# A change to a kernel

A Trainium2 kernel in Tile for eight cores. Each change is traced through the code before it is run; then its result is given, and at the end why.

## The inputs

From the reference program:

~~~python
kernel_name = 'mk_seq_preln_d1_jaxref_r8_71cda4'
~~~

The reference program's inputs, by name, type and shape, before any split over the cores:

~~~text
L0_attn_x: bfloat16 [16, 256, 128]
L0_attn_w_q: bfloat16 [16, 128]
L0_attn_b_q: bfloat16 [16]
L0_attn_w_k: bfloat16 [16, 128]
L0_attn_b_k: bfloat16 [16]
L0_ffn_Wqkv: bfloat16 [6, 128, 3072]
L0_ffn_q_scale: bfloat16 [6, 64]
L0_ffn_k_scale: bfloat16 [6, 64]
L0_ffn_Wo: bfloat16 [6, 1024, 128]
L0_ffn_ln_g: bfloat16 [6, 128]
L0_ffn_ln_b: bfloat16 [6, 128]
L0_ffn_W1: bfloat16 [6, 128, 682]
L0_ffn_b1: bfloat16 [6, 682]
L0_ffn_W2: bfloat16 [6, 341, 128]
L0_ffn_b2: bfloat16 [6, 128]
~~~

## The kernel

This version passes the check below.

~~~python
import numpy as np
import ml_dtypes
import concourse.bass as bass
import concourse.tile as tile
from concourse import mybir
F32 = mybir.dt.float32
BF = mybir.dt.bfloat16
ALU = mybir.AluOpType
ACTF = mybir.ActivationFunctionType
PSUM = bass.MemoryType.PSUM
DEPTH, H, D, DIM, N = 6, 16, 64, 128, 256
INNER = 341
NLE = "natural_log_exp_and_others"
SH = 24.0 * float(np.log(2.0))
def input_shard_spec():
    return {"L0_attn_x": (("core_a", "core_b", "hbm"), None, None)}
def _consts():
    c = np.zeros((128, 128 + 128 + 4 + 288 + 384 + 1024 + 128), np.float32)
    o = 0
    c[:, 0:128] = np.eye(128)
    c[:, 128:256] = 1.0 / 128
    for p in range(128):
        c[p, 256 + p // 32] = 1.0
    o = 260
    s = np.arange(128)[:, None]
    t = np.arange(160)[None, :]
    ok = (t >= s) & (t <= s + 32)
    c[:, o : o + 160] = np.where(ok, 0.0, -1e30)
    c[:, o + 160 : o + 288] = np.where(ok[:, :128], 0.0, -1e30)
    o += 288
    t = np.arange(256)[None, :]
    c[:, o : o + 256] = np.where(t >= s, 0.0, -1e30)
    c[:, o + 256 : o + 384] = np.where(t[:, :128] >= s, 0.0, -1e30)
    o += 384
    half = np.arange(0, D, 2, dtype=np.float32)
    inv = (1.0 / 10000.0 ** (half / D)).astype(np.float32)
    tt = np.arange(N, dtype=np.float32)
    fr = (tt[:, None] * inv[None, :]).astype(np.float64)
    base = ((half + 0.4 * D) / (1.4 * D)).astype(np.float64)
    power = (tt - N // 2) / 16.0
    sc = base[None, :] ** power[:, None]
    tabs = [np.cos(fr) * sc, np.sin(fr) * sc, np.cos(fr) / sc, np.sin(fr) / sc]
    for i, tb in enumerate(tabs):
        c[:, o + i * 256 : o + (i + 1) * 256] = np.tile(tb.T, (4, 1))
    c[:, 1956:2084] = np.eye(128) - 1.0 / 128
    return c.astype(ml_dtypes.bfloat16)
DEBUG = False
LAT = 0.07
BON = 5.0
ACT_LOAD = 1.3
class Buf:
    def __init__(self, tag):
        self.tag, self.slot, self.tile, self.left, self.free_at = tag, None, None, 0, 0.0
    def __getitem__(self, k):
        return self.tile[k]
class Op:
    def __init__(self, engs, emit, kind, name):
        self.engs, self.emit, self.kind, self.name = engs, emit, kind, name
        self.preds, self.succs, self.uses = set(), set(), []
        self.fin = None
class Plan:
    def __init__(self, slots):
        self.ops, self.lastw, self.readers = [], {}, {}
        self.slots = slots
        self.bias = 0.0
    def op(self, engs, emit, r=(), w=(), kind=None, name="", bonus=0.0):
        o = Op(engs, emit, kind, name)
        o.bonus = bonus + self.bias
        keys_r, keys_w = list(r), list(w)
        for k in keys_r:
            if k in self.lastw:
                o.preds.add(self.lastw[k])
        for k in keys_w:
            if k in self.lastw:
                o.preds.add(self.lastw[k])
            for x in self.readers.get(k, ()):
                o.preds.add(x)
        for k in keys_r + keys_w:
            b = k[0] if isinstance(k, tuple) else k
            if isinstance(b, Buf):
                if b not in o.uses:
                    o.uses.append(b)
                    b.left += 1
        for k in keys_r:
            self.readers.setdefault(k, []).append(o)
        for k in keys_w:
            self.lastw[k] = o
            self.readers[k] = []
        o.preds.discard(o)
        for p in o.preds:
            p.succs.add(o)
        self.ops.append(o)
        return o
    def run(self, engines, load_nle, dma):
        for o in reversed(self.ops):
            c = min(c for _, c in o.engs)
            o.prio = c + max([LAT + s.prio for s in o.succs], default=0.0)
        for o in self.ops:
            o.prio += o.bonus
        free = {e: 0.0 for e in engines}
        slot_free = {t: [0.0] * len(v) for t, v in self.slots.items()}
        npred = {o: len(o.preds) for o in self.ops}
        avail = {o: 0.0 for o in self.ops}
        ready = [o for o in self.ops if not npred[o]]
        aset, gel = "nle", 0
        end = 0.0
        busy = {e: 0.0 for e in engines}
        self.log = []
        while ready:
            best = None
            for o in ready:
                t = avail[o]
                ok = True
                for b in o.uses:
                    if b.slot is not None:
                        continue
                    s = [x for x in slot_free[b.tag] if x is not None]
                    if not s:
                        ok = False
                        break
                    t = max(t, min(s))
                if not ok:
                    continue
                for e, c in o.engs:
                    pen = 0.0
                    st = t if e == "DMA" else max(t, free[e])
                    if e == "ACT" and o.kind == "nle" and aset == "gelu":
                        st = max(t, free[e] + ACT_LOAD)
                        pen = 2.0 if gel % 3 else 0.0
                    elif e == "ACT" and o.kind == "gelu" and aset == "nle":
                        st = max(t, free[e] + ACT_LOAD)
                    k = (st + pen, -o.prio)
                    if best is None or k < best[0]:
                        best = (k, o, e, c, st)
            assert best is not None, (
                [o.name for o in ready],
                {t: sum(x is None for x in v) for t, v in slot_free.items()},
            )
            _, o, e, c, st = best
            if e == "ACT" and o.kind == "nle" and aset == "gelu":
                load_nle()
                aset = "nle"
            elif e == "ACT" and o.kind == "gelu":
                aset = "gelu"
                gel += 1
            for b in o.uses:
                if b.slot is not None:
                    continue
                fr = slot_free[b.tag]
                b.slot = min((i for i in range(len(fr)) if fr[i] is not None and fr[i] <= st + 1e-9), key=lambda i: fr[i])
                fr[b.slot] = None
                b.tile = self.slots[b.tag][b.slot]
            if e == "DMA":
                if o.emit is not None:
                    o.emit(dma)
            else:
                o.emit(engines[e])
                free[e] = st + c
                busy[e] += c
            fin = st + c
            self.log.append((st, c, e, o.name))
            end = max(end, fin)
            for b in o.uses:
                b.left -= 1
                b.free_at = max(b.free_at, fin + LAT)
                if b.left == 0:
                    slot_free[b.tag][b.slot] = b.free_at
            ready.remove(o)
            for s in o.succs:
                npred[s] -= 1
                avail[s] = max(avail[s], fin + LAT)
                if npred[s] == 0:
                    ready.append(s)
        assert not any(npred.values())
        self.end, self.busy = end, busy
def kernel(tc, ins, outs):
    nc = tc.nc
    out = outs[0]
    cd = nc.inline_tensor(_consts(), name="consts0")
    import contextlib
    with contextlib.ExitStack() as es:
        cp = es.enter_context(tc.tile_pool(name="const", bufs=1))
        pp = es.enter_context(tc.tile_pool(name="psum", bufs=1, space=PSUM))
        banks = [pp.tile([128, 512], F32, name=f"bank{i}") for i in range(4)]
        simt = pp.tile([128, 4, 512], F32, name="simt")
        def slots(tag, n, shape, dt=BF):
            return [cp.tile(shape, dt, name=f"{tag}{i}") for i in range(n)]
        SL = {
            "m": banks,
            "sim": [simt],
            "xs": slots("xs", 4, [128, 256]),
            "qk": slots("qk", 4, [128, 2, 2, 256]),
            "sq": slots("sq", 6, [128, 2, 2, 256]),
            "m1": slots("m1", 10, [128, 2, 2, 256]),
            "m2": slots("m2", 3, [128, 2, 2, 256]),
            "va": slots("va", 3, [128, 2, 16, 65]),
            "rl": slots("rl", 4, [128, 32], F32),
            "rb": slots("rb", 4, [128, 32]),
            "rx": slots("rx", 8, [128, 2, 2, 4, 32]),
            "qr": slots("qr", 3, [128, 2, 2, 256]),
            "pe": slots("pe", 3, [128, 4, 288]),
            "osb": slots("osb", 4, [128, 2, 4, 64]),
            "oT": slots("oT", 2, [128, 8, 256]),
            "xq": slots("xq", 2, [128, 256]),
            "rlf": slots("rlf", 2, [128, 256], F32),
            "rsf": slots("rsf", 2, [128, 256]),
            "xnf": slots("xnf", 2, [128, 256]),
            "ge": slots("ge", 3, [128, 256]),
            "hT": slots("hT", 2, [128, 3, 256]),
            "xn0": slots("xn0", 2, [128, 2, 129]),
            "xnT": slots("xnT", 2, [128, 256]),
            "qk0": slots("qk0", 2, [16, 2, 256]),
            "pe0": slots("pe0", 2, [128, 384]),
            "sm": slots("sm", 8, [128, 16], F32),
            "wq": slots("wq", 3, [128, 2, 2, 16, 32]),
            "wv": slots("wv", 3, [128, 1024]),
            "wo": slots("wo", 3, [128, 8, 128]),
            "w1": slots("w1", 3, [128, 2 * INNER]),
            "w2": slots("w2", 3, [128, 3, 128]),
            "T1": slots("T1", 2, [128, 2, 2, 256]),
            "T2": slots("T2", 2, [128, 2, 2, 256]),
            "w1g": slots("w1g", 2, [128, 2 * INNER]),
            "y0": slots("y0", 2, [128, 128], F32),
        }
        Pl = Plan(SL)
        op = Pl.op
        ENG = {"ACT": nc.scalar, "DVE": nc.vector, "POOL": nc.gpsimd, "PE": nc.tensor}
        def f32v(b, shape):
            t = b.tile
            n = int(np.prod(shape[1:]))
            v = t[0 : shape[0], 0:n]
            if len(shape) == 2:
                return v
            names = "abcdef"[: len(shape) - 1]
            return v.rearrange("p (" + " ".join(names) + ") -> p " + " ".join(names), **{k: s for k, s in zip(names, shape[1:])})
        def bfv(b, shape):
            n = int(np.prod(shape[1:]))
            v = b.tile[:].bitcast(BF)[0 : shape[0], 0:n]
            if len(shape) == 2:
                return v
            names = "abcdef"[: len(shape) - 1]
            return v.rearrange("p (" + " ".join(names) + ") -> p " + " ".join(names), **{k: s for k, s in zip(names, shape[1:])})
        def tt2(n):
            return [("DVE", (66 + n / 2) / 960)]
        def tt1(n):
            return [("DVE", (62 + n) / 960)]
        def actp(n, ap=0):
            return [("ACT", (61 + n) / 1200 + 0.093 * ap)]
        def acts(n, ap=0):
            return [("ACT", (112 + n) / 1200 + 0.093 * ap)]
        def mm(cnt, n):
            return [("PE", cnt * max(0.03, n / 1950.0))]
        def pool2(n):
            return [("POOL", 0.07 + 0.002 * n)]
        def pool1(n):
            return [("POOL", 0.07 + 0.00083 * n)]
        def load(name, t, cost, *pairs, eng=None):
            for dst, src in pairs:
                (eng or nc.sync).dma_start(out=dst, in_=src)
            op([("DMA", cost)], None, w=[name])
        x = cp.tile([128, 4, 128], BF, name="x")
        cs = cp.tile([128, 2084], BF, name="cs")
        wqk = cp.tile([32, 128], BF, name="wqk")
        bqk = cp.tile([16, 2], BF, name="bqk")
        scn = cp.tile([12, 64], BF, name="scn")
        lnn = cp.tile([18, 128], BF, name="lnn")
        b1n = cp.tile([6, 2 * INNER], BF, name="b1n")
        load("x", x, 2.5, (x[:], ins["L0_attn_x"][:, :, :].rearrange("b (c p) d -> p (b c) d", p=128)))
        load("cs", cs, 3.5, (cs[:], cd[:, :]))
        load("wqk", wqk, 3.0, (wqk[0:16, :], ins["L0_attn_w_q"][:, :]), (wqk[16:32, :], ins["L0_attn_w_k"][:, :]), eng=nc.scalar)
        load(
            "bqk", bqk, 4.0,
            (bqk[:, 0:1], ins["L0_attn_b_q"][:].rearrange("(p o) -> p o", o=1)),
            (bqk[:, 1:2], ins["L0_attn_b_k"][:].rearrange("(p o) -> p o", o=1)),
            eng=nc.scalar,
        )
        load("scn", scn, 4.5, (scn[0:6, :], ins["L0_ffn_q_scale"][:, :]), (scn[6:12, :], ins["L0_ffn_k_scale"][:, :]), eng=nc.gpsimd)
        load(
            "lnn", lnn, 5.5,
            (lnn[0:6, :], ins["L0_ffn_ln_g"][:, :]),
            (lnn[6:12, :], ins["L0_ffn_ln_b"][:, :]),
            (lnn[12:18, :], ins["L0_ffn_b2"][:, :]),
            eng=nc.gpsimd,
        )
        load("b1n", b1n, 6.0, (b1n[:], ins["L0_ffn_b1"][:, :]), eng=nc.gpsimd)
        def load_w(l):
            wq, wv, wo, w1, w2 = (Buf(t) for t in ("wq", "wv", "wo", "w1", "w2"))
            src = ins["L0_ffn_Wqkv"][l, :, 0:2048].rearrange("p (q h a d) -> p q a h d", q=2, h=16, a=2)
            c0 = 8.0 if l == 0 else 14.0
            def lq(E):
                for q in range(2):
                    for a in range(2):
                        E.dma_start(out=wq[:, q, a, :, :], in_=src[:, q, a, :, :])
            op([("DMA", c0)], lq, w=[wq], name=f"ldq{l}")
            op([("DMA", c0 + 1)], lambda E: E.dma_start(out=wv[:], in_=ins["L0_ffn_Wqkv"][l, :, 2048:3072]), w=[wv])
            op(
                [("DMA", c0 + 2)],
                lambda E: E.dma_start(out=wo[:], in_=ins["L0_ffn_Wo"][l, :, :].rearrange("(c p) d -> p c d", p=128)),
                w=[wo],
            )
            op([("DMA", c0 + 3)], lambda E: E.dma_start(out=w1[:], in_=ins["L0_ffn_W1"][l, :, :]), w=[w1])
            def l2(E):
                E.dma_start(out=w2[:, 0:2, :], in_=ins["L0_ffn_W2"][l, 0:256, :].rearrange("(c p) d -> p c d", p=128))
                E.dma_start(out=w2[0:85, 2, :], in_=ins["L0_ffn_W2"][l, 256:341, :])
            op([("DMA", c0 + 4)], l2, w=[w2])
            return wq, wv, wo, w1, w2
        ident = cs[:, 0:128]
        onesm = cs[:, 128:256]
        bones = cs[:, 256:260]
        mask = cs[:, 260:548]
        mask0 = cs[:, 548:932]
        bt = cs[:, 932:1956].rearrange("p (k t) -> p k t", k=4)
        cent = cs[:, 1956:2084]
        identf = cp.tile([128, 128], F32, name="identf")
        epst = cp.tile([128, 2], F32, name="epst")
        yT = cp.tile([128, 2, 257], F32, name="yT")
        x1 = cp.tile([128, 4, 128], F32, name="x1")
        rra = cp.tile([128, DEPTH * 2 * 4 * 2, 4], F32, name="rra")
        rr0 = cp.tile([128, 4], F32, name="rr0")
        mine = cp.tile([128, 2, 256], BF, name="mine")
        op(tt2(64), lambda E: E.tensor_copy(identf[:], ident), r=["cs"], w=["identf"])
        def init(E):
            E.memset(epst[:, 0:1], 1e-5)
            E.memset(epst[:, 1:2], 0.5 * SH)
            for t in SL["xn0"]:
                E.memset(t[:, :, 128:129], 1.0)
            E.memset(yT[:, :, 0:1], 0.0)
        op([("DVE", 0.4)], init, w=["init", "xn0"])
        def initv(E):
            for t in SL["va"]:
                E.memset(t[:, :, :, 64:65], 1.0)
        op([("POOL", 0.4)], initv, w=["init2"])
        def transpose_to(dst, src, n, rk, wk, parts=128):
            pt = Buf("m")
            op(mm(1, n), lambda E: E.transpose(bfv(pt, [parts, n]), src, ident[0:n, 0:n]), r=[rk, "cs"], w=[pt])
            op(tt1(n), lambda E: E.tensor_copy(dst, bfv(pt, [parts, n])), r=[pt], w=[wk])
        wqkT = cp.tile([128, 32], BF, name="wqkT")
        transpose_to(wqkT[:], wqk[:], 32, "wqk", "wqkT")
        bqkf = cp.tile([16, 2], F32, name="bqkf")
        op(tt1(2), lambda E: E.tensor_copy(bqkf[:], bqk[:]), r=["bqk"], w=["bqkf"])
        rep = cp.tile([12, 2, 4, 32], BF, name="rep")
        op(
            tt1(256),
            lambda E: E.tensor_copy(rep[:], scn[:].rearrange("p (a d) -> p a d", a=2).unsqueeze(2).to_broadcast([12, 2, 4, 32])),
            r=["scn"], w=["rep"],
        )
        qsc = cp.tile([128, 2, 12], F32, name="qsc")
        for a in range(2):
            transpose_to(qsc[:, a, :], rep[:, a, :, :].rearrange("p h d -> p (h d)"), 12, "rep", ("qsc", a))
        lnT = cp.tile([128, 18], F32, name="lnT")
        transpose_to(lnT[:], lnn[:], 18, "lnn", "lnT")
        lnTb = cp.tile([128, 18], BF, name="lnTb")
        op(tt1(18), lambda E: E.tensor_copy(lnTb[:], lnT[:]), r=["lnT"], w=["lnTb"])
        b1T = cp.tile([128, 2, 3, 6], F32, name="b1T")
        CH = [(0, 128), (128, 128), (256, 85)]
        for j in range(2):
            for m, (o, n) in enumerate(CH):
                transpose_to(b1T[0:n, j, m, :], b1n[:, j * INNER + o : j * INNER + o + n], 6, "b1n", ("b1T", j, m), parts=n)
        def ln_tok(dst, src, rk, wk):
            sm = Buf("sm")
            st, mv, rs = (lambda: sm[:, 0:6]), (lambda: sm[:, 6:8]), (lambda: sm[:, 8:9])
            def stats(E):
                E.bn_stats(st(), src())
                E.bn_aggr(mv(), st())
            op([("DVE", 0.35)], stats, r=rk, w=[(sm, 0)])
            def rstd(E):
                E.activation(rs(), mv()[:, 1:2], ACTF.Ln, bias=epst[:, 0:1])
                E.activation(rs(), rs(), ACTF.Exp, scale=-0.5)
            op([("ACT", 0.5)], rstd, r=[(sm, 0), "init"], w=[(sm, 1)], kind="nle")
            op(
                tt2(128),
                lambda E: E.tensor_scalar(dst(), src(), mv()[:, 0:1], rs(), op0=ALU.subtract, op1=ALU.mult),
                r=rk + [(sm, 0), (sm, 1)], w=wk,
            )
        def stage0(b):
            xn, xnT, qk0, pe = Buf("xn0"), Buf("xnT"), Buf("qk0"), Buf("pe0")
            for c in range(2):
                ln_tok(lambda c=c: xn[:, c, 0:128], lambda c=c: x[:, 2 * b + c, :], ["x", "xn0"], [(xn, c)])
            pt0 = Buf("m")
            def tr(E):
                for c in range(2):
                    E.transpose(bfv(pt0, [128, 256])[:, c * 128 : c * 128 + 128], xn[:, c, 0:128], ident)
            op(mm(2, 128), tr, r=[(xn, 0), (xn, 1), "cs"], w=[pt0])
            op(tt2(256), lambda E: E.tensor_copy(xnT[:], bfv(pt0, [128, 256])), r=[pt0], w=[xnT])
            pq = Buf("m")
            def proj(E):
                for j in range(2):
                    E.matmul(f32v(pq, [16, 2, 256])[:, j, :], wqkT[:, j * 16 : j * 16 + 16], xnT[:], start=True, stop=True)
            op(mm(2, 256), proj, r=[xnT, "wqkT"], w=[pq])
            def bias(E):
                for j in range(2):
                    E.tensor_scalar(qk0[:, j, :], f32v(pq, [16, 2, 256])[:, j, :], bqkf[:, j : j + 1], None, op0=ALU.add)
            op([("DVE", 0.66)], bias, r=[pq, "bqkf"], w=[qk0])
            pss = Buf("m")
            def sim(E):
                p = f32v(pss, [128, 384])
                E.matmul(p, ident, mask0, start=True, stop=True, skip_group_check=True)
                E.matmul(p[:, 0:256], qk0[:, 1, 0:128], qk0[:, 0, :], start=False, stop=True, skip_group_check=True)
                E.matmul(p[:, 256:384], qk0[:, 1, 128:256], qk0[:, 0, 128:256], start=False, stop=True, skip_group_check=True)
            op(mm(3, 256), sim, r=[qk0, "cs"], w=[pss])
            op(actp(384), lambda E: E.activation(pe[:], f32v(pss, [128, 384]), ACTF.Exp, scale=0.25), r=[pss], w=[pe], kind="nle")
            for c in range(2):
                po = Buf("m")
                def pv(E, c=c, po=po):
                    p = f32v(po, [128, 129])
                    if c == 0:
                        E.matmul(p, pe[:, 0:128], xn[:, 0, :], start=True, stop=True)
                    else:
                        E.matmul(p, pe[:, 128:256], xn[:, 0, :], start=True, stop=False)
                        E.matmul(p, pe[:, 256:384], xn[:, 1, :], start=False, stop=True)
                op(mm(1 + c, 129), pv, r=[pe, (xn, 0), (xn, 1)], w=[po])
                j = 2 * b + c
                def norm(E, j=j, po=po):
                    p = f32v(po, [128, 129])
                    E.reciprocal(rr0[:, j : j + 1], p[:, 128:129])
                    E.scalar_tensor_tensor(x1[:, j, :], p[:, 0:128], rr0[:, j : j + 1], x[:, j, :], op0=ALU.mult, op1=ALU.add)
                op([("DVE", 0.3)], norm, r=[po, "x"], w=[("x1", j)])
                y0 = Buf("y0")
                ln_tok(lambda y0=y0: y0[:], lambda j=j: x1[:, j, :], [("x1", j)], [y0])
                pt = Buf("m")
                op(
                    [("PE", 0.4)],
                    lambda E, pt=pt, y0=y0: E.transpose(f32v(pt, [128, 128]), y0[:], identf[:]),
                    r=[y0, "identf"], w=[pt],
                )
                op(
                    tt1(128),
                    lambda E, pt=pt, c=c: E.tensor_copy(yT[:, b, 1 + c * 128 : 129 + c * 128], f32v(pt, [128, 128])),
                    r=[pt, "init"], w=[("yT", b)] if c else [("yT0", b)],
                )
        def prep_w(l):
            wq, wv, wo, w1, w2 = load_w(l)
            T1, T2 = Buf("T1"), Buf("T2")
            for q in range(2):
                for a in range(2):
                    sc = qsc[:, a, q * 6 + l : q * 6 + l + 1]
                    for k, Tt in enumerate((T1, T2)):
                        op(
                            [("POOL", 0.3), ("DVE", 0.14)],
                            lambda E, k=k, Tt=Tt, q=q, a=a, sc=sc: E.tensor_scalar(
                                Tt[:, q, a, :], bt[:, 2 * q + k, :], sc, -1.0 if (k and a) else 1.0, op0=ALU.mult, op1=ALU.mult
                            ),
                            r=["cs", ("qsc", a)], w=[(Tt, q, a)], name=f"T{l}",
                        )
            w1g = Buf("w1g")
            op(
                [("POOL", 0.65), ("DVE", 0.25)],
                lambda E: E.tensor_scalar(w1g[:], w1[:], lnT[:, l : l + 1], 1.0, op0=ALU.mult, op1=ALU.mult),
                r=["lnT", w1], w=[w1g], name=f"w1g{l}",
            )
            b1e = cp.tile([128, 2, 3], F32, name=f"b1e{l}")
            pb = Buf("m")
            def b1mm(E):
                for j in range(2):
                    for m, (o, n) in enumerate(CH):
                        E.matmul(
                            f32v(pb, [128, 2, 3])[0:n, j, m : m + 1], w1[:, j * INNER + o : j * INNER + o + n], lnTb[:, 6 + l : 7 + l],
                            start=True, stop=True,
                        )
            op(mm(6, 64), b1mm, r=[w1, "lnTb"], w=[pb], name=f"b1mm{l}")
            def b1add(E):
                p = f32v(pb, [128, 2, 3])
                E.tensor_tensor(b1e[:, :, 0:2], p[:, :, 0:2], b1T[:, :, 0:2, l], op=ALU.add)
                E.tensor_tensor(b1e[0:85, :, 2], p[0:85, :, 2], b1T[0:85, :, 2, l], op=ALU.add)
            op([("DVE", 0.14)], b1add, r=[pb] + [("b1T", j, m) for j in range(2) for m in range(3)], w=[("b1e", l)], name=f"b1add{l}")
            return dict(wq=wq, wv=wv, wo=wo, w1=w1g, w2=w2, T1=T1, T2=T2, b1=b1e)
        def shift(b):
            xs = Buf("xs")
            op(
                [("POOL", 0.3)], lambda E: E.tensor_copy(xs[64:128, :], yT[64:128, b, 0:256]),
                r=[("yT", b), ("yT0", b)], w=[(xs, 1)], name=f"shift{b}",
            )
            op(
                [("POOL", 0.3)], lambda E: E.tensor_copy(xs[0:64, :], yT[0:64, b, 1:257]),
                r=[("yT", b), ("yT0", b)], w=[(xs, 0)], name=f"shift{b}",
            )
            return xs
        def layer(l, b, W):
            nm = f"{l}.{b}."
            Pl.bias = bb = BON * (1 - b)
            xs = shift(b)
            X = [(xs, 0), (xs, 1)]
            va = Buf("va")
            m1s, rxs = [], []
            sqs = []
            for g in range(4):
                Pl.bias = bb - 1.5 * g
                qk, sq, m1, m2 = Buf("qk"), Buf("sq"), Buf("m1"), Buf("m2")
                m1s.append(m1)
                sqs.append(sq)
                for q in range(2):
                    pq = Buf("m")
                    def proj(E, g=g, q=q, pq=pq):
                        for a in range(2):
                            E.matmul(
                                f32v(pq, [128, 2, 256])[:, a, :], W["wq"][:, q, a, 4 * g : 4 * g + 4, :].rearrange("p h d -> p (h d)"), xs[:],
                                start=True, stop=True,
                            )
                    op(mm(2, 256), proj, r=X + [W["wq"]], w=[pq], name=nm + f"proj{g}{q}")
                    op(
                        actp(512),
                        lambda E, pq=pq, q=q, qk=qk: E.activation(qk[:, q, :, :], f32v(pq, [128, 2, 256]), ACTF.Copy),
                        r=[pq], w=[(qk, q)], name=nm + f"evac{g}{q}",
                    )
                    op(
                        pool2(512),
                        lambda E, q=q, qk=qk, sq=sq: E.tensor_tensor(sq[:, q, :, :], qk[:, q, :, :], qk[:, q, :, :], op=ALU.mult),
                        r=[(qk, q)], w=[(sq, q)], name=nm + f"sq{g}{q}",
                    )
                fl = lambda t: t[:].rearrange("p q a t -> p (q a t)")
                for k, (mt, Tn) in enumerate(((m1, "T1"), (m2, "T2"))):
                    op(
                        tt2(1024),
                        lambda E, mt=mt, Tn=Tn, qk=qk: E.tensor_tensor(fl(mt), fl(qk), fl(W[Tn]), op=ALU.mult),
                        r=[(qk, 0), (qk, 1)] + [(W[Tn], q, a) for q in range(2) for a in range(2)],
                        w=[(mt, 0), (mt, 1)], name=nm + f"{Tn}{g}",
                    )
                for a in range(2):
                    op(
                        tt2(512),
                        lambda E, a=a, m1=m1, m2=m2: E.tensor_tensor(m1[:, :, a, :], m1[:, :, a, :], m2[:, :, 1 - a, :], op=ALU.add),
                        r=[(m2, 1 - a), (m1, a)], w=[(m1, a)], name=nm + f"add{g}{a}",
                    )
                if g % 2 == 1:
                    gh = g // 2
                    pss = Buf("m")
                    def ssmm(E, gh=gh, pss=pss):
                        p = f32v(pss, [128, 2, 2, 2, 4])
                        for gg in range(2):
                            for c in range(2):
                                for q in range(2):
                                    for a in range(2):
                                        E.matmul(
                                            p[:, gg, c, q, :], sqs[2 * gh + gg][:, q, a, c * 128 : c * 128 + 128], bones,
                                            start=(a == 0), stop=(a == 1),
                                        )
                    op(mm(32, 4), ssmm, r=[(sqs[2 * gh + i], q) for i in range(2) for q in range(2)] + ["cs"], w=[pss], name=nm + f"ss{gh}")
                    rl, rb = Buf("rl"), Buf("rb")
                    op(
                        tt1(32),
                        lambda E, pss=pss, rl=rl: E.tensor_scalar(rl[:], f32v(pss, [128, 32]), 1e-24, None, op0=ALU.max),
                        r=[pss], w=[rl], name=nm + f"max{gh}",
                    )
                    def rsq(E, rl=rl, rb=rb):
                        E.activation(rl[:], rl[:], ACTF.Ln, scale=float(2.0**24))
                        E.activation(rb[:], rl[:], ACTF.Exp, scale=-0.5, bias=epst[:, 1:2])
                    op([("ACT", 0.36)], rsq, r=[rl, "init"], w=[rl, rb], kind="nle", name=nm + f"rsq{gh}")
                    for gg in range(2):
                        rx = Buf("rx")
                        rxs.append(rx)
                        op(
                            pool1(512),
                            lambda E, gg=gg, rx=rx, rb=rb: E.tensor_copy(
                                rx[:].rearrange("p c q h d -> p (c q h) d"),
                                rb[:, 16 * gg : 16 * gg + 16].unsqueeze(2).to_broadcast([128, 16, 32]),
                            ),
                            r=[rb], w=[rx], name=nm + f"rx{2*gh+gg}",
                        )
            Pl.bias = bb
            for g in range(4):
                c, hf = g // 2, g % 2
                pv_ = Buf("m")
                op(
                    mm(1, 512),
                    lambda E, c=c, hf=hf, pv_=pv_: E.matmul(
                        f32v(pv_, [128, 512]), xs[:, c * 128 : c * 128 + 128], W["wv"][:, hf * 512 : hf * 512 + 512], start=True, stop=True
                    ),
                    r=X + [W["wv"]], w=[pv_], name=nm + f"v{g}",
                )
                op(
                    actp(512) + tt1(512),
                    lambda E, c=c, hf=hf, pv_=pv_: (
                        E.activation(va[:, c, hf * 8 : hf * 8 + 8, 0:64], f32v(pv_, [128, 8, 64]), ACTF.Copy)
                        if E is nc.scalar
                        else E.tensor_copy(va[:, c, hf * 8 : hf * 8 + 8, 0:64], f32v(pv_, [128, 8, 64]))
                    ),
                    r=[pv_, "init2"], w=[(va, c, hf)], name=nm + f"vev{g}",
                )
            oT = Buf("oT")
            pw = None
            for g in range(4):
                Pl.bias = bb - 1.5 * g
                pr, qr, sim, pe, osb = Buf("m"), Buf("qr"), Buf("sim"), Buf("pe"), Buf("osb")
                rx, m1 = rxs[g], m1s[g]
                def rtr(E, pr=pr, rx=rx):
                    for q in range(2):
                        for c in range(2):
                            E.transpose(
                                bfv(pr, [128, 2, 256])[:, q, c * 128 : c * 128 + 128], rx[:, c, q, :, :].rearrange("p h d -> p (h d)"), ident
                            )
                op(mm(4, 128), rtr, r=[rx, "cs"], w=[pr], name=nm + f"rtr{g}")
                op(
                    tt2(1024),
                    lambda E, pr=pr, qr=qr, m1=m1: E.tensor_tensor(
                        qr[:], m1[:], bfv(pr, [128, 2, 256]).unsqueeze(2).to_broadcast([128, 2, 2, 256]), op=ALU.mult
                    ),
                    r=[pr, (m1, 0), (m1, 1)], w=[qr], name=nm + f"qr{g}",
                )
                def simf(E, sim=sim, qr=qr):
                    for i in range(4):
                        E.matmul(sim[:, i, 0:288], ident, mask, start=True, stop=True, skip_group_check=True)
                    for kc in range(2):
                        for a in range(2):
                            for i in range(4):
                                r = slice(32 * i, 32 * i + 32)
                                o, n = (0, 160) if kc == 0 else (160, 128)
                                E.matmul(
                                    sim[:, i, o : o + n],
                                    qr[r, 1, a, kc * 128 : kc * 128 + 128],
                                    qr[r, 0, a, kc * 128 : kc * 128 + n],
                                    start=False, stop=True, tile_position=(32 * i, 0), skip_group_check=True,
                                )
                op([("PE", 1.5)], simf, r=[qr, "cs"], w=[sim], name=nm + f"sim{g}")
                op(
                    actp(1152),
                    lambda E, pe=pe, sim=sim: E.activation(pe[:], sim[:, :, 0:288], ACTF.Exp, scale=8.0),
                    r=[sim], w=[pe], kind="nle", name=nm + f"exp{g}",
                )
                for c in range(2):
                    po = Buf("m")
                    def pv(E, g=g, c=c, po=po, pe=pe):
                        p = f32v(po, [128, 4, 65])
                        for i in range(4):
                            lh = pe[:, i, 0:128] if c == 0 else pe[:, i, 160:288]
                            E.matmul(p[:, i, :], lh, va[:, c, 4 * g + i, :], start=(i == 0), stop=True, skip_group_check=True)
                        if c == 1:
                            for i in range(4):
                                E.matmul(p[0:32, i, :], pe[:, i, 128:160], va[:, 0, 4 * g + i, :], start=False, stop=True, skip_group_check=True)
                    op(mm(4 + 4 * c, 80), pv, r=[pe, (va, 0, g // 2)] + ([(va, 1, g // 2)] if c else []), w=[po], name=nm + f"pv{g}{c}")
                    ri = ((l * 2 + b) * 4 + g) * 2 + c
                    def norm(E, c=c, po=po, osb=osb, ri=ri):
                        p = f32v(po, [128, 4, 65])
                        E.reciprocal(rra[:, ri, :], p[:, :, 64])
                        E.tensor_tensor(osb[:, c, :, :], p[:, :, 0:64], rra[:, ri, :].unsqueeze(2).to_broadcast([128, 4, 64]), op=ALU.mult)
                    op([("DVE", 0.41)], norm, r=[po], w=[(osb, c)], name=nm + f"norm{g}{c}")
                pt = Buf("m")
                def otr(E, pt=pt, osb=osb):
                    p = bfv(pt, [128, 2, 256])
                    for k in range(2):
                        for c in range(2):
                            E.transpose(p[:, k, c * 128 : c * 128 + 128], osb[:, c, 2 * k : 2 * k + 2, :].rearrange("p h d -> p (h d)"), ident)
                op(mm(4, 128), otr, r=[(osb, 0), (osb, 1), "cs"], w=[pt], name=nm + f"otr{g}")
                op(
                    actp(512) + tt2(512),
                    lambda E, g=g, pt=pt: (
                        E.activation(oT[:, 2 * g : 2 * g + 2, :], bfv(pt, [128, 2, 256]), ACTF.Copy)
                        if E is nc.scalar
                        else E.tensor_copy(oT[:, 2 * g : 2 * g + 2, :], bfv(pt, [128, 2, 256]))
                    ),
                    r=[pt], w=[(oT, g)], name=nm + f"oev{g}",
                )
            Pl.bias = bb
            pw = Buf("m")
            for part, ks in enumerate((range(0, 6), range(6, 8))):
                def womm(E, ks=ks):
                    for k in ks:
                        E.matmul(f32v(pw, [128, 256]), W["wo"][:, k, :], oT[:, k, :], start=(k == 0), stop=(k == 7))
                op(
                    mm(len(ks), 256), womm, r=[(oT, g) for g in ((0, 1, 2) if part == 0 else (3,))] + [W["wo"]],
                    w=[pw], name=nm + f"wo{part}",
                )
            op(
                tt1(256),
                lambda E: E.tensor_tensor(yT[:, b, 1:257], f32v(pw, [128, 256]), yT[:, b, 1:257], op=ALU.add),
                r=[pw], w=[("yT", b)], name=nm + "res1",
            )
            xs2 = shift(b)
            X2 = [(xs2, 0), (xs2, 1)]
            pc, xq, pvv, rlf, rsf, xnf, hT = Buf("m"), Buf("xq"), Buf("m"), Buf("rlf"), Buf("rsf"), Buf("xnf"), Buf("hT")
            op(mm(1, 256), lambda E: E.matmul(f32v(pc, [128, 256]), cent, xs2[:], start=True, stop=True), r=X2 + ["cs"], w=[pc], name=nm + "cent")
            op(actp(256), lambda E: E.activation(xq[:], f32v(pc, [128, 256]), ACTF.Square), r=[pc], w=[xq], name=nm + "xq")
            op(mm(1, 256), lambda E: E.matmul(f32v(pvv, [128, 256]), onesm, xq[:], start=True, stop=True), r=[xq, "cs"], w=[pvv], name=nm + "var")
            def rstd(E):
                E.activation(rlf[:], f32v(pvv, [128, 256]), ACTF.Ln, bias=epst[:, 0:1])
                E.activation(rsf[:], rlf[:], ACTF.Exp, scale=-0.5)
            op([("ACT", 0.264 + 0.31 + 0.09)], rstd, r=[pvv, "init"], w=[rlf, rsf], kind="nle", name=nm + "rstd")
            op(
                tt1(256), lambda E: E.tensor_tensor(xnf[:], f32v(pc, [128, 256]), rsf[:], op=ALU.mult), r=[pc, rsf], w=[xnf], name=nm + "xn"
            )
            for m, (o, n) in enumerate(CH):
                ph, ge = Buf("m"), Buf("ge")
                def w1mm(E, o=o, n=n, ph=ph):
                    for j in range(2):
                        E.matmul(
                            f32v(ph, [128, 2, 256])[0:n, j, :], W["w1"][:, j * INNER + o : j * INNER + o + n], xnf[:], start=True, stop=True
                        )
                op(mm(2, 256), w1mm, r=[xnf, W["w1"]], w=[ph], name=nm + f"w1_{m}")
                op(
                    actp(256, 1),
                    lambda E, m=m, n=n, ph=ph, ge=ge: E.activation(
                        ge[0:n, :], f32v(ph, [128, 2, 256])[0:n, 1, :], ACTF.Gelu, bias=W["b1"][0:n, 1, m : m + 1]
                    ),
                    r=[ph, ("b1e", l)], w=[ge], kind="gelu", name=nm + f"gelu{m}",
                )
                op(
                    tt1(256),
                    lambda E, m=m, n=n, ph=ph, ge=ge: E.scalar_tensor_tensor(
                        hT[0:n, m, :], f32v(ph, [128, 2, 256])[0:n, 0, :], W["b1"][0:n, 0, m : m + 1], ge[0:n, :], op0=ALU.add, op1=ALU.mult
                    ),
                    r=[ph, ge, ("b1e", l)], w=[(hT, m)], name=nm + f"glu{m}",
                )
            py = Buf("m")
            def w2mm(E):
                for m, (o, n) in enumerate(CH):
                    E.matmul(f32v(py, [128, 256]), W["w2"][0:n, m, :], hT[0:n, m, :], start=(m == 0), stop=(m == 2))
            op(mm(3, 256), w2mm, r=[(hT, m) for m in range(3)] + [W["w2"]], w=[py], name=nm + "w2")
            op(
                tt1(256),
                lambda E: E.scalar_tensor_tensor(
                    yT[:, b, 1:257], f32v(py, [128, 256]), lnT[:, 12 + l : 13 + l], yT[:, b, 1:257], op0=ALU.add, op1=ALU.add
                ),
                r=[py, "lnT"], w=[("yT", b)], name=nm + "res2",
            )
        for b in range(2):
            stage0(b)
        Ws = [prep_w(l) for l in range(DEPTH)]
        for l in range(DEPTH):
            for b in range(2):
                layer(l, b, Ws[l])
        Pl.bias = 0.0
        for b in range(2):
            for c in range(2):
                pt = Buf("m")
                j = 2 * b + c
                op(
                    [("PE", 0.4)],
                    lambda E, pt=pt, b=b, c=c: E.transpose(f32v(pt, [128, 128]), yT[:, b, 1 + c * 128 : 129 + c * 128], identf[:]),
                    r=[("yT", b), ("yT0", b), "identf"], w=[pt],
                )
                op(
                    tt1(128),
                    lambda E, pt=pt, b=b, c=c, j=j: E.tensor_tensor(
                        mine[:, b, c * 128 : c * 128 + 128], f32v(pt, [128, 128]), x1[:, j, :], op=ALU.add
                    ),
                    r=[pt, ("x1", j)], w=[("mine", b, c)],
                )
        ET = mybir.EngineType
        with tc.manual_schedule(engines={ET.Activation, ET.DVE, ET.PE, ET.Pool}):
            nc.scalar.preload_act_table_set(NLE)
            Pl.run(ENG, lambda: nc.scalar.preload_act_table_set(NLE), nc.sync)
        if DEBUG:
            print("model end", Pl.end, Pl.busy)
        every = cp.tile([128, 8, 512], BF, name="every")
        with tc.collective(replica_groups=[list(range(8))], shared_outs=[every[:]], sems=1) as cc:
            (recv,) = cc.sems
            cc.remote_dma_broadcast_einops(every[:], mine[:].rearrange("p b f -> p (b f)"), remote_sem=recv, repeat="R p f -> S p R f")
            cc.wait_inc(recv, 16, acquire=[every[:]])
        for r in range(8):
            eng = nc.sync if r % 2 == 0 else nc.scalar
            eng.dma_start(
                out=out[2 * r : 2 * r + 2, :, :].rearrange("b (c p) d -> p (b c) d", p=128),
                in_=every[:, r, :].rearrange("p (j d) -> p j d", d=128),
            )
~~~

## The check

Each version is built for the chip and then run in the instruction-level simulator with its race detector on. The run must end, and the outputs must be finite and agree with the reference within bounds. A version can fail by a data race, a semaphore race, a deadlock, NaN or inf, wrong values, a read of memory that it has not written, or a refusal by the build. The simulator fills memory that was never written with NaN and refuses most reads of bytes that still belong to an earlier tile. Tile gives a tile its slot at its first write; tiles of one tag take their slots in the order in which the code first writes them, while other ready work may be reordered; a deadlock over slots is found when the kernel is built.

## Change 1, to the kernel above

~~~diff
--- before.py
+++ after.py
@@ -181,13 +181,13 @@
     with contextlib.ExitStack() as es:
         cp = es.enter_context(tc.tile_pool(name="const", bufs=1))
         pp = es.enter_context(tc.tile_pool(name="psum", bufs=1, space=PSUM))
-        banks = [pp.tile([128, 512], F32, name=f"bank{i}") for i in range(4)]
+        banks = [pp.tile([128, 512], F32, name=f"bank{i}") for i in range(4)] * 2
         simt = pp.tile([128, 4, 512], F32, name="simt")
         def slots(tag, n, shape, dt=BF):
             return [cp.tile(shape, dt, name=f"{tag}{i}") for i in range(n)]
         SL = {
             "m": banks,
-            "sim": [simt],
+            "sim": [simt, simt],
             "xs": slots("xs", 4, [128, 256]),
             "qk": slots("qk", 4, [128, 2, 2, 256]),
             "sq": slots("sq", 6, [128, 2, 2, 256]),
~~~

### Trace

1. Hunk, first line: `banks` becomes a list of eight entries built with `* 2`, so entries 0–3 and 4–7 are the same four tile objects `bank0`..`bank3`. It feeds slot tag `"m"`. Hunk, second line: `"sim": [simt, simt]`, two entries, one 4-bank tile. No new tile, shape or semaphore; `_consts`, loads and the collective are untouched.

2. Space. `pp` still creates four [128, 512] F32 tiles (2 KiB each) and `simt` (8 KiB). The sum is 4·2048 + 8192 = 16384 bytes, exactly the 16 KiB of a PSUM partition, as before. Slicing and bitcasting the entries is unchanged, so no refusal arises from size.

3. What the planner now believes. `slot_free = {t: [0.0] * len(v) ...}` gives `m` eight independent free times and `sim` two. `b.tile = self.slots[b.tag][b.slot]` maps slot 4 to `bank0`, 5 to `bank1`, 6 to `bank2`, 7 to `bank3`. Question: does anything link slot 0 and slot 4? Dependencies in `op` are keyed on `Buf` objects, not on tiles, and `fr[b.slot] = None` marks only one entry. Nothing links them.

4. Does Tile restore correctness? Tile orders accesses to the same tile by the order in which instructions are emitted. If a write of B is emitted before the read of A, that read is ordered after B's write, and it receives B's data. This prevents a data race, but not the loss of A. Waits follow one emission order, so no cycle arises either. The outcome therefore depends on whether the planner emits such an order.

5. `sim` by hand. `simf` of group A occupies PE for 1.5 and takes slot 0. Its `exp` becomes available at fin + LAT = fin + 0.07, later if ACT is busy. PE is free at fin. A second `simf` whose `qr` is ready has st = fin, with slot 1 free, so its key is smaller and it is emitted first. It writes `sim[:, i, 0:288]` with `start=True` over the same banks. Then `exp` A reads group B's scores. With two batches and four groups per layer, a ready second `qr` is plausible on many trips; in the earlier list of one slot, `if not s` blocked it.

6. `m` by hand, on six ready `b1n` transposes with idle PE and DVE. They start at t, t+0.03, ..., t+0.15; copies cost (62+6)/960 = 0.071. Copy 0 starts at t+0.10, copy 1 at t+0.171. The sixth transpose starts at t+0.15. From fresh slots it takes slot 5 = `bank1`, before copy 1 is emitted. Copy 1 then reads the sixth transpose's values. The exact times depend on other ready work, but the mechanism is general: the choice by smallest `fr[i]` rotates through eight entries, so a buffer living across about four further allocations is overwritten.

7. Long-lived buffers. `pw` is held from `wo0` to `wo1`, while group 3's `pv`, `otr` and the other batch's `proj`, `v` allocate more `m` buffers. `pc` is held from `cent` to `xn`. A `start=True` matmul in the alias clears the written bits of the bank, and `wo1` with `start=False` then adds to or overwrites foreign contents; the Trainium skill's PSUM page states that such a mistake raises no error on the chip. Whether a group check objects to the open `pw` group is not shown.

8. Finite or not? The same bank is viewed as BF16 by `bfv` (`rtr`, `otr`, `transpose_to`) and as F32 by `f32v` (`proj`, `v`, `pv`). An fp32 result read as BF16 exposes low mantissa halves as numbers; about one in 256 arbitrary patterns has an all-ones exponent, which is NaN or inf. Also `rstd` takes `ACTF.Ln` of `pvv`: if a projection with negative values lies there, Ln yields NaN. `rsq` is guarded by `max` at 1e-24, yet a wrong norm may make `rb` large and `Exp` with scale 8.0 overflow.

9. Unwritten memory: each read covers bytes its own producer wrote earlier, in the same tile object, so no never-written read follows. The collective tail is unchanged and closes.

10. Forecast: the planner overcommits four banks as eight and one `simt` as two, so buffers are overwritten before they are read. Corruption over twelve layer passes is nearly certain; mixed BF16/F32 views and the Ln make NaN or inf the likeliest first sight, with finite wrong values second, and a group check a distant third.

Verdict before the run: it produces NaN or inf (chance of passing: 3 in 100).

### Result

The version produced NaN or inf.

~~~text
concourse.bass_interp.WorkerFailure: Worker process crashed during simulation: 1 (exit code 1), 2 (exit code 1), 3 (exit code 1), 4 (exit code 1), 5 (exit code 1), 6 (exit code 1), 7 (exit code 1), 8 (exit code 1)
Worker 1 raised bass_rust.NonfiniteError: bank3_103 has 3 nan elements, 0.390625%
(The other workers' errors are in this exception's `raised`, and on stderr.)
~~~

## Why change 1 failed

Another version passed the same check. Against the failing version:

~~~diff
--- before.py
+++ after.py
@@ -45,7 +45,7 @@
     c[:, 1956:2084] = np.eye(128) - 1.0 / 128
     return c.astype(ml_dtypes.bfloat16)
 DEBUG = False
-LAT = 0.07
+LAT = 0.0
 BON = 5.0
 ACT_LOAD = 1.3
 class Buf:
@@ -181,13 +181,13 @@
     with contextlib.ExitStack() as es:
         cp = es.enter_context(tc.tile_pool(name="const", bufs=1))
         pp = es.enter_context(tc.tile_pool(name="psum", bufs=1, space=PSUM))
-        banks = [pp.tile([128, 512], F32, name=f"bank{i}") for i in range(4)] * 2
+        banks = [pp.tile([128, 512], F32, name=f"bank{i}") for i in range(4)]
         simt = pp.tile([128, 4, 512], F32, name="simt")
         def slots(tag, n, shape, dt=BF):
             return [cp.tile(shape, dt, name=f"{tag}{i}") for i in range(n)]
         SL = {
             "m": banks,
-            "sim": [simt, simt],
+            "sim": [simt],
             "xs": slots("xs", 4, [128, 256]),
             "qk": slots("qk", 4, [128, 2, 2, 256]),
             "sq": slots("sq", 6, [128, 2, 2, 256]),
~~~

The code decides this case. `* 2` repeats the same four tile objects, so `m` slots s and s+4 are one bank, while `slot_free` counts them separately and `Plan.op` orders bank accesses only by `Buf`. A later `Buf` can therefore be written into a bank before the earlier `Buf`'s reader is emitted, and Tile then faithfully orders that wrong sequence.

In the message, 3 elements being 0.390625% means a view of 768 elements, which is 128·6. Among the bank reads, that fits the BF16 copy `bfv(pt, [parts, n])` of a full-height `b1n` transpose into `b1T` (85·6 is 510). Three NaNs in such a copy are likely the low halves of an fp32 result that another `Buf` wrote into bank3 first. The transposed biases alone would be finite. The message does not name the overwriting instruction.

The repaired `banks` list removes this by giving each `m` slot its own tile. Restoring `"sim": [simt]` removes the same double claim there. Both lines cure a double claim rather than silence the check. The third differing line, `LAT = 0.0`, only changes the delay that the planner assumes and is not part of the cure: the kernel at the top has neither double claim and passed with `LAT = 0.07`.

On a chip (not run) the harm would remain: the emitted order itself loses the transposed biases, and `b1add` uses `b1T`, so it is not only the checker that objects.

The trace in hindsight. Steps 3, 4 and 6 decided it: separate slot entries over one bank, with emission order losing data, shown on the `b1n` transposes that the message's 768 elements fit. Their times recount: 0.03 per transpose, 68/960 = 0.071 per copy, and 0.15 before 0.171.

Step 6, "Copy 1 then reads the sixth transpose's values": in written order the sixth has n = 85, so it replaces 85 of the 128 partitions.

Step 8's mixed-view mechanism is the likely source; its `Ln` and overflow routes are not what was reported. Steps 5 and 7 stay unconfirmed. Step 7 left a group check open; the printed message names none. The passing version has neither double claim.

To carry over. When a hand-written planner's slot list is lengthened, check that each entry is a distinct tile: if the planner tracks slots by index, aliased entries let a new buffer overwrite one still waiting for its reader, and Tile's ordering of accesses cannot restore the lost data.
